# A change to a kernel

A Trainium2 kernel in raw Bass. Each change is traced through the code before it is run; then its result is given, and at the end why.

## The inputs

From the reference program:

~~~python
kernel_name = 'mk_prb_d1_jaxref_r8_66ae17'
_drawn_inputs = setup_inputs
def setup_inputs(seed: int=0):
    np.random.seed(seed)
    _w = jnp.asarray
    def _L0_attn_setup():
        import jax, jax.numpy as jnp
        import numpy as np
        HIDDEN = 256
        HEADS = 16
        HEAD_DIM = HIDDEN // HEADS
        NEG = -10000000000.0
        key = jax.random.key(seed)
        k1, k2, k3 = jax.random.split(key, 3)
        x = jax.random.normal(k1, (2, 256, HIDDEN), dtype=jnp.float32)
        w_qkv = jax.random.normal(k2, (HIDDEN, 3 * HIDDEN), dtype=jnp.float32) / np.sqrt(HIDDEN)
        w_out = jax.random.normal(k3, (HIDDEN, HIDDEN), dtype=jnp.float32) / np.sqrt(HIDDEN)
        return {'x': x, 'w_qkv': w_qkv, 'w_out': w_out}
    _L0_attn_in = _L0_attn_setup()
    def _L0_ffn_setup():
        import jax, jax.numpy as jnp
        import numpy as np
        BF16 = jnp.bfloat16
        E4M3 = jnp.float8_e4m3fn
        FEATURES = 256
        HIDDEN = 1024
        B, S = (4, 256)
        def _qdot(x, w, out_dtype=BF16):
            return jnp.dot(x.astype(E4M3), w.astype(E4M3), preferred_element_type=out_dtype)
        key = jax.random.key(seed)
        k1, k2, k3 = jax.random.split(key, 3)
        x = jax.random.normal(k1, (B, S, FEATURES), dtype=BF16)
        w_gating = jax.random.normal(k2, (2, FEATURES, HIDDEN), dtype=jnp.float32) / np.sqrt(FEATURES)
        w_linear = jax.random.normal(k3, (HIDDEN, FEATURES), dtype=jnp.float32) / np.sqrt(HIDDEN)
        return {'x': x, 'w_gating': w_gating, 'w_linear': w_linear}
    _L0_ffn_in = _L0_ffn_setup()
    _d = {'L0_attn_x': _L0_attn_in['x'], 'L0_attn_w_qkv': _L0_attn_in['w_qkv'], 'L0_attn_w_out': _L0_attn_in['w_out'], 'L0_ffn_w_gating': _L0_ffn_in['w_gating'], 'L0_ffn_w_linear': _L0_ffn_in['w_linear']}
    _x0 = _d['L0_attn_x']
    _d['L0_attn_x'] = jax.random.normal(jax.random.fold_in(jax.random.key(seed), 1), (16, 256, 256), dtype=_x0.dtype)
    del _x0
    return _d
def setup_inputs(seed=0):
    import zlib
    import numpy as np
    out = dict(_drawn_inputs(seed))
    spreads = {}
    factors = {}
    for name, (base, spread) in spreads.items():
        noise = np.random.default_rng([zlib.crc32(name.encode()), seed]).standard_normal(out[name].shape)
        drawn = base * np.exp(spread * noise) if base else spread * noise
        out[name] = jnp.asarray(drawn.astype(out[name].dtype))
    for name, factor in factors.items():
        out[name] = (out[name] * factor).astype(out[name].dtype)
    return out
~~~

## The kernel

This version passes the check below. Parts that the changes do not touch are left out, as marked.

~~~python
from contextlib import ExitStack
import concourse.bass as bass
from concourse import mybir
F32 = mybir.dt.float32
F32R = mybir.dt.float32r
BF16 = mybir.dt.bfloat16
FP8 = mybir.dt.float8e4
ALU = mybir.AluOpType
ACT = mybir.ActivationFunctionType
AXIS_X = mybir.AxisListType.X
P = 128
EPS = 1e-5
MASKED = -1e30
def attention_ffn(nc, x, w_qkv, w_out, w_gating, w_linear, out):
    B, S, D = x.shape
    H = 16
    DH = D // H
    HID = w_linear.shape[0]
    KD = D // P
    TILES = B * S // P
    CT = 4
    C = CT * P
    CHUNKS = TILES // CT
    J = HID // P
    QT = S // P
# ... lines 26 to 28 left out
    GROUPS = 4
    LAST = B - 1
# ... lines 31 to 37 left out
    xt_store = nc.dram_tensor("xt_store", (B, P, 2 * KD, S), F32, kind="Internal").ap()
    ctx = ExitStack()
    with ctx:
# ... lines 41 to 44 left out
        xres = sb("xres", [P, TILES, D], F32)
        stack = [sb(f"stack{i}", [P, PAIRS, QT, 2, P], F32R) for i in range(NB)]
        arena = sb("arena", [P, UNITS, 2, 512], F32)
        wg_raw = arena[:, :, :, :].rearrange("p n e b -> p (n e b)")[:, 0:2 * KD * HID].rearrange("p (g k n) -> p g k n", g=2, k=KD)
        wl_raw = arena[:, :, :, :].rearrange("p n e b -> p (n e b)")[:, 2 * KD * HID:2 * KD * HID + J * D].rearrange("p (j n) -> p j n", j=J)
        w_raw = sb("w_raw", [P, KD, 4 * D], F32)
        wq_part = sb("wq_part", [P, 2, KD, 4 * D], F32R)
        wg8 = sb("wg8", [P, 2, KD, HID], FP8)
        wl8 = sb("wl8", [P, J, D], FP8)
        xn = sb("xn", [P, CT, D], F32)
        xt_part = sb("xt_part", [P, 2, KD, C], F32R)
        x8 = sb("x8", [P, 2, KD, C], FP8)
        gate = sb("gate", [P, 2, C], BF16)
        act8 = sb("act8", [P, 2, J, C], FP8)
        ffn = sb("ffn", [P, 2, 2, D], BF16)
# ... lines 60 to 67 left out
        xs = [sb(f"xs{i}", [P, 2, KD, S], F32R) for i in range(2)]
        qk_part = sb("qk_part", [P, 2, QT, 4, P], F32R)
        spare = qk_part[0:2 * DH, 0, 0, :, :].bitcast(F32).rearrange("p (t a) s -> p t a s", a=2)
        v_aug = [sb(f"v_aug{i}", [P, QT, H, 2 * DH], F32) for i in range(3)]
        row_max = sb("row_max", [P, 2, 32], F32)
        max_rows = sb("max_rows", [P, 2, 32], F32)
        y = [w_raw[:, 0, i * QT * D:(i + 1) * QT * D].rearrange("p (t d) -> p t d", t=QT) for i in range(2)]
        causal = sb("causal", [P, QT, P], BF16)
# ... lines 76 to 81 left out
        ps = ctx.enter_context(nc.psum_tensor("ps", [P, 8, 512], F32))
        gate_ps, up_ps, xt_ps = [ps[:, i, :] for i in (0, 1)], [ps[:, i, :] for i in (2, 3)], [ps[:, i, :] for i in (4, 5)]
        max_ps, misc = ps[:, 3:6, :], ps[:, 6:8, :]
        down_ps = [misc[:, 0, :], misc[:, 1, :]]
        x0_in = [sem(f"x0_in{i}") for i in range(2)]
        x_in = [sem(f"x_in{i}") for i in range(CHUNKS - 1)]
# ... lines 88 to 94 left out
        xt_ready, xt_hi, x8_done, xt_lo, xt_stored = sem("xt_ready"), sem("xt_hi"), sem("x8_done"), sem("xt_lo"), sem("xt_stored")
        gate_ready, up_ready, gelu_done, act_done = sem("gate_ready"), sem("up_ready"), sem("gelu_done"), sem("act_done")
        down_ready, ffn_done, residual_done = sem("down_ready"), sem("ffn_done"), sem("residual_done")
# ... lines 98 to 100 left out
        qk_lo = [sem(f"qk_lo{i}") for i in range(2)]
# ... lines 102 to 107 left out
        exp_ready, exp_done = sem("exp_ready"), sem("exp_done")
        p_masked = [sem(f"p_masked{i}") for i in range(2)]
        pv_ready, o_by_q_done = sem("pv_ready"), sem("o_by_q_done")
        den_done, o_norm_done = sem("den_done"), sem("o_norm_done")
        ot_ready, ot_hi, ot_lo, ot_used = sem("ot_ready"), sem("ot_hi"), sem("ot_lo"), sem("ot_used")
        y_copied, y_done, y_summed = sem("y_copied"), sem("y_done"), sem("y_summed")
# ... lines 114 to 117 left out
        def qk_bank(b, u):
            return ps[:, 4 + u, :] if b == 0 else misc[:, u, :]
        def v_bank(b):
            return ps[:, 4, :] if b == 0 else misc[:, 0 if b <= 2 else 1, :]
# ... lines 122 to 127 left out
        def has(b):
            return 0 <= b < B
        def turned(b, c):
            return 2 * b + c + 1
        def pv_bank(b, c):
            if 2 * b + c == 2 * LAST + 1:
                return ps[:, 5, :]
            return misc[:, 1 if 2 * b + c >= 2 * LAST - 1 else 0, :]
        def out_bank(b):
            return ps[:, 3, :] if b == LAST else ps[:, 4, :] if b == LAST - 1 else misc[:, 0, :]
# ... lines 138 to 140 left out
        def _(sp):
            def load_x(c, n, done):
                sp.dma_start(xres[:, c * CT:(c + n) * CT, :], x_tiles[:, c * CT:(c + n) * CT, :]).then_inc(done, 16)
            for i in range(2):
                half = slice(i * CT // 2, (i + 1) * CT // 2)
                sp.dma_start(xres[:, half, :], x_tiles[:, half, :]).then_inc(x0_in[i], 16)
# ... lines 147 to 156 left out
            def store_xt(c):
                sp.wait_ge(xt_lo, KD * (c + 1))
# ... lines 159 to 163 left out
            sp.dma_start(w_raw[:, :, 0:3 * D], w_qkv.rearrange("(k p) n -> p k n", p=P)).then_inc(wq_in, 16)
            sp.dma_start(w_raw[:, :, 3 * D:4 * D], w_out.rearrange("(k p) n -> p k n", p=P)).then_inc(wq_in, 16)
            load_x(4, 1, x_in[3])
            def load_ahead(c):
                if c + 4 < CHUNKS:
# ... lines 169 to 175 left out
            for c in range(1, CHUNKS - 2):
                store_xt(c)
                load_ahead(c)
            def load_xs(b):
                if b >= 2:
                    sp.wait_ge(v_ready, b - 1)
                if b == 2:
                    sp.wait_ge(xt_stored, 16 * B)
                sp.dma_start(xs[b % 2][:, :, :, :].rearrange("p a k s -> p (a k) s").bitcast(F32),
                             xt_store[b]).then_inc(xs_in[b % 2], 16)
            def fill_stack(b, g):
                sp.wait_ge(qk_lo[g], b + 1)
                if b >= NB:
                    sp.wait_ge(exp_ready, 2 * (GROUPS * (b - NB) + 2 * (g + 1)))
# ... lines 190 to 198 left out
            def store_y(b):
                sp.wait_ge(*((y_summed, b - LAST + 3) if b >= LAST - 2 else (y_done, b + 1)))
                sp.dma_start(out_tiles[b], y[b % 2][:, :, :]).then_inc(y_stored[b % 2], 16)
            sp.wait_ge(xt_stored, 16 * (B - 4))
            load_xs(0)
            load_xs(1)
            store_xt(CHUNKS - 2)
            store_xt(CHUNKS - 1)
# ... lines 207 to 212 left out
            for s in range(B + 3):
                if has(s - 1) and s < B:
                    place_max(s - 1, 1)
                if s >= 1 and has(s + 1):
                    fill_stack(s + 1, 0)
                    fill_stack(s + 1, 1)
                if has(s):
# ... lines 220 to 222 left out
                if has(s + 3):
                    load_xs(s + 3)
                if has(s - 3):
                    store_y(s - 3)
            for i in range(2):
                sp.wait_ge(y_stored[i], 16 * (B // 2))
        @block.gpsimd
        def _(pool):
# ... lines 231 to 241 left out
            def find_rstd(c):
                pool.wait_ge(stats_done, c + 1)
                settled(pool)
                nc.gpsimd.tensor_scalar(var_eps[:], mean_var[:, :, 1], EPS, None, ALU.add).then_inc(eps_added, 1)
# ... lines 246 to 249 left out
            def normalize(c, i):
                pool.wait_ge(rstd_done, c + 1)
                pool.wait_ge(xt_ready, KD * c)
                return nc.gpsimd.tensor_scalar(xn[:, i, :], xres[:, c * CT + i, :], mean_var[:, i, 0:1], rstd[:, i:i + 1],
# ... lines 254 to 256 left out
            def add_ffn(c, i):
                pool.wait_ge(ffn_done, 2 * c + i + 1)
                t = c * CT + 2 * i
                nc.gpsimd.tensor_tensor(xres[:, t:t + 2, :], xres[:, t:t + 2, :], ffn[:, i], ALU.add).then_inc(residual_done, 1)
            def split_wq(i):
                cols = slice(i * D, (i + 1) * D)
                pool.wait_ge(wq_hi_done, i + 1)
                for k in range(KD):
                    last = nc.gpsimd.tensor_tensor(by_row(wq_part[:, 1, k, cols], i), by_head(w_raw[:, k, cols], i),
                                                   by_row(wq_part[:, 0, k, cols].bitcast(F32), i), ALU.subtract)
                last.then_inc(wq_split, 1)
            def make_masks():
# ... lines 269 to 273 left out
                for half in range(2):
                    part = above[64 * half:64 * half + 64, :]
                    last = nc.gpsimd.affine_select(part, part, pattern=[[-1, 64]], compare_op=ALU.is_ge,
                                                   fill=MASKED, base=0, channel_multiplier=1)
                    link(last)
# ... lines 279 to 282 left out
            def make_spare():
                link(nc.gpsimd.memset(spare[:, :, :, :], 0.0))
                for u in range(2):
                    for row, t, side, first, many, value in ((0, 0, 0, 0, 64, MASKED), (0, 0, 1, 64, 64, 1.0), (1, 1, 0, 0, 64, MASKED),
                                                             (1, 1, 1, 64, 64, 1.0), (DH - 1, 0, 1, 0, P, -1.0), (DH - 1, 1, 1, 0, P, -1.0)):
                        part = spare[:, t, side, first:first + many]
                        last = nc.gpsimd.affine_select(part, part, pattern=[[0, many]], compare_op=ALU.not_equal, fill=value,
                                                       base=-(DH * u + row), channel_multiplier=1)
                        if u == 0 or row < DH - 1 or t == 0:
                            link(last)
                last.then_inc(spare_made, 1)
            make_masks()
            for c in range(CHUNKS):
                if c >= 2:
                    add_ffn(c - 2, 1)
                if c + 2 < CHUNKS:
                    find_rstd(c + 2)
                if c == 0:
# ... lines 301 to 310 stand in the diff
                    split_wq(c - 2)
            add_ffn(CHUNKS - 2, 1)
            def mask(b, c, ii):
                h = GROUPS * b + 2 * c + ii
                pool.wait_ge(exp_done, 2 * h + 1)
                width = 2 * P if ii else P
# ... lines 317 to 319 left out
                pool.wait_ge(exp_done, 2 * h + 2)
# ... lines 321 to 323 left out
            def split_ot(b, c):
                pool.wait_ge(ot_hi, 2 * b + c + 1)
                nc.gpsimd.tensor_tensor(ot_part[b % 2][:, 1, c, :], ot_raw[:, c, :], ot_part[b % 2][:, 0, c, :].bitcast(F32),
                                        ALU.subtract).then_inc(ot_lo, 1)
            def add_x(b):
                pool.wait_ge(y_copied, b + 1)
                nc.gpsimd.tensor_tensor(y[b % 2][:, :, :], y[b % 2][:, :, :], xres[:, b * QT:(b + 1) * QT, :], ALU.add).then_inc(y_done, 1)
            mask(0, 0, 0)
            mask(0, 0, 1)
            mask(0, 1, 0)
# ... lines 334 to 341 stand in the diff
                    split_ot(s - 2, 0)
                    mask(s - 1, 1, 0)
                    split_ot(s - 2, 1)
                    continue
                if has(s - 3):
                    add_x(s - 3)
                mask(s - 1, 1, 0)
                split_ot(s - 2, 0)
# ... lines 350 to 360 stand in the diff
                return xres[:, bass.ds(c * CT + i, 1), :].rearrange("p a d -> p (a d)")
            def find_stats(c, i):
                if c == 0 and i % 2 == 0:
                    dve.wait_ge(x0_in[i // 2], 16)
                elif i == 0:
                    dve.wait_ge(x_in[c - 1], 16)
# ... lines 367 to 369 left out
            def aggregate(c):
                dve.wait_ge(stats_step, c + 1)
                settled(dve)
                for i in range(CT):
                    last = nc.vector.bn_aggr(mean_var[:, i, :], stats[:, i, :])
                last.then_inc(stats_done, 1)
            def normalize(c, i):
                if i == 0:
                    dve.wait_ge(rstd_done, c + 1)
                    if c != 0:
                        dve.wait_ge(xt_ready, KD * c)
# ... lines 381 to 384 left out
            def split_xt(c, k):
                dve.wait_ge(xt_hi, KD * c + k + 1)
                nc.vector.tensor_tensor(xt_part[:, 1, k, :], xt_ps[k][:], xt_part[:, 0, k, :].bitcast(F32),
                                        ALU.subtract).then_inc(xt_lo, 1)
# ... lines 389 to 391 left out
            for i in range(CT):
                find_stats(0, i)
            aggregate(0)
            for i in range(CT):
                normalize(0, i)
            dve.wait_ge(wg_in[0], 16)
# ... lines 398 to 405 stand in the diff
                                        qk_part[:, g, :, QHI:KLO, :].bitcast(F32), ALU.subtract).then_inc(qk_lo[g], 1)
            def multiply(c, j):
                dve.wait_ge(gelu_done, J * c + j + 1)
                dve.wait_ge(up_ready, J * c + j + 1)
                settled(dve)
                nc.vector.tensor_tensor(act8[:, c % 2, j, :], up_ps[j % 2][:], gate[:, j % 2, :], ALU.mult, saturate=False).then_inc(act_done, 1)
            for j in range(J):
                multiply(0, j)
                if j == 0:
                    aggregate(1)
                if j == 1:
                    dve.wait_ge(wg_in[1], 16)
# ... lines 418 to 425 stand in the diff
            aggregate(2)
            for j in range(J):
                multiply(1, j)
                if j in (0, 1):
                    split_xt(1, j)
                if j == 2:
                    for i in range(2):
                        normalize(2, i)
                if 3 <= j <= 4:
                    for i in range(2):
# ... lines 436 to 449 stand in the diff
                    if c + 2 < CHUNKS and j in (2, 3):
                        for i in range(2):
                            find_stats(c + 2, 2 * (j - 2) + i)
                    if c + 2 < CHUNKS and j == 4:
                        aggregate(c + 2)
                    if c + 1 < CHUNKS and j in (4, 6):
                        split_xt(c + 1, j // 2 - 2)
                    if c + 2 < CHUNKS and j >= 6:
# ... lines 458 to 464 stand in the diff
                heads, width = (2, 2 * P) if ii else (4, P)
                to = row_max[:, c, 0:2 * PAIRS].rearrange("p (u h t) -> p t u h", t=QT, u=2)
                nc.vector.tensor_reduce(to[:, ii, :, 4 - heads:4], max_ps[:, 0:2, :].rearrange("p e (h k) -> p e h k", k=width),
                                        axis=AXIS_X, op=ALU.max).then_inc(max_done, 1)
                dve.wait_ge(max_ready, 2 * g + 2)
                for i in range(2):
                    col = PAIRS * ii + QT * i + 1
                    last = nc.vector.tensor_tensor_reduce(
                        masked[:, i, :], max_ps[:, 2, i * 2 * P:(i + 1) * 2 * P],
                        causal[:, :, :].rearrange("p a k -> p (a k)"), 1.0, -3e38,
                        ALU.add, ALU.max, row_max[:, c, col:col + 1])
                last.then_inc(max_done, 1)
            def turn_max(b, c):
                dve.wait_ge(max_done, 2 * (GROUPS * b + 2 * (c + 1)))
# ... lines 479 to 483 left out
            def o_to_rows(b, c):
                dve.wait_ge(pv_ready, 2 * b + c + 1)
                nc.vector.transpose(o_by_q, pv_bank(b, c)).then_inc(o_by_q_done, 1)
            def normalize_o(b, c):
                done = 2 * b + c + 1
                o = o_by_q.rearrange("p (k e) -> p k e", e=2 * DH)
                dve.wait_ge(o_by_q_done, done)
                nc.vector.reciprocal(r_den[:, :], o[:, :, DH]).then_inc(den_done, 1)
                dve.wait_ge(den_done, done)
                nc.vector.tensor_tensor(o_norm[:, :].rearrange("p (k u d) -> p u k d", u=2, d=DH),
                                        o.rearrange("p (u k) e -> p u k e", u=2)[:, :, :, 0:DH],
                                        r_den[:, :].rearrange("p (u k) -> p u k", u=2).unsqueeze(3).broadcast_to([P, 2, S // 32, DH]),
                                        ALU.mult).then_inc(o_norm_done, 1)
                dve.wait_ge(o_norm_done, done)
                if b >= 1:
                    dve.wait_ge(ot_lo, done - 2)
                nc.vector.transpose(ot_raw[:, c, :], o_norm[:, :]).then_inc(ot_ready, 1)
            def round_o(b, c):
                dve.wait_ge(ot_ready, 2 * b + c + 1)
                dve.wait_ge(ot_lo, 2 * b + c)
                dve.wait_ge(ot_used, 2 * b + c - 3)
                nc.vector.tensor_copy(ot_part[b % 2][:, 0, c, :], ot_raw[:, c, :]).then_inc(ot_hi, 1)
            def split_o(b, c):
                dve.wait_ge(ot_hi, 2 * b + c + 1)
                dve.wait_ge(ot_lo, 2 * b + c)
                nc.vector.tensor_tensor(ot_part[b % 2][:, 1, c, :], ot_raw[:, c, :], ot_part[b % 2][:, 0, c, :].bitcast(F32),
                                        ALU.subtract).then_inc(ot_lo, 1)
            def sum_y(b):
                dve.wait_ge(ot_used, 2 * b + 2)
                dve.wait_ge(y_stored[b % 2], 16 * (b // 2))
# ... lines 514 to 519 stand in the diff
            find_max(0, 1, 0)
            split_qk(2, 0)
            find_max(0, 1, 1)
            turn_max(0, 1)
            find_max(1, 0, 0)
            split_qk(2, 1)
            find_max(1, 0, 1)
# ... lines 527 to 530 left out
            for s in range(2, B):
                o_to_rows(s - 2, 0)
                find_max(s, 0, 0)
                normalize_o(s - 2, 0)
                if has(s + 1):
                    split_qk(s + 1, 0)
                    split_qk(s + 1, 1)
                find_max(s, 0, 1)
                turn_max(s, 0)
                o_to_rows(s - 2, 1)
                find_max(s, 1, 0)
# ... lines 542 to 559 stand in the diff
            def cast_x(c, k):
                act.wait_ge(xt_ready, KD * c + k + 1)
                settled(act)
                nc.scalar.copy(x8[:, c % 2, k, :], xt_ps[k][:], saturate=False).then_inc(x8_done, 1)
            def round_xt(c, k):
                if c >= 1 and k == 0:
                    act.wait_ge(xt_stored, 16 * (C // S) * c)
                nc.scalar.copy(xt_part[:, 0, k, :], xt_ps[k][:]).then_inc(xt_hi, 1)
            def gelu(c, j):
                act.wait_ge(gate_ready, J * c + j + 1)
                if J * c + j >= 2:
                    act.wait_ge(act_done, J * c + j - 1)
                nc.scalar.activation(gate[:, j % 2, :], gate_ps[j % 2][:], ACT.Gelu_apprx_tanh).then_inc(gelu_done, 1)
            def copy_ffn(c, i):
# ... lines 574 to 580 stand in the diff
                cols = slice(i * D, (i + 1) * D)
                for k in range(KD):
                    last = nc.scalar.copy(by_row(wq_part[:, 0, k, cols], i), by_head(w_raw[:, k, cols], i))
                last.then_inc(wq_hi_done, 1)
            def copy_qk(b, g):
                act.wait_ge(qk_ready[g], b + 1)
                if b == 0:
                    act.wait_ge(stack_spare, 16 * NB)
                if b >= 1:
                    act.wait_ge(stacked[g], 48 * b)
                made = qk_bank(b, g).rearrange("p (a t s) -> p t a s", a=2, t=QT)
                nc.scalar.copy(qk_part[:, g, :, QHI:KLO, :], made).then_inc(qk_hi[g], 1)
            def evacuate_v(b):
# ... lines 594 to 598 left out
                nc.scalar.copy(v_aug[b % 3][:, :, :, 0:DH], v_bank(b).rearrange("p (t h d) -> p t h d", t=QT, h=H)).then_inc(v_done, 1)
            def exponent(b, c, ii):
                h = GROUPS * b + 2 * c + ii
# ... lines 602 to 604 left out
                nc.scalar.activation(arena[:, 3 * c + 2 * ii, :, :], exp_banks(b, ii)[:, 0:2, :], ACT.Exp).then_inc(exp_done, 1)
                act.wait_ge(exp_ready, 2 * h + 2)
                nc.scalar.activation(arena[:, 3 * c + 1, ii, :], exp_banks(b, ii)[:, 2, :], ACT.Exp).then_inc(exp_done, 1)
            def round_ot(b, c):
                act.wait_ge(ot_ready, 2 * b + c + 1)
                if b == 0:
                    act.wait_ge(xt_stored, 16 * B)
                else:
                    if b >= 2:
                        act.wait_ge(ot_used, 2 * b + c - 3)
                nc.scalar.copy(ot_part[b % 2][:, 0, c, :], ot_raw[:, c, :]).then_inc(ot_hi, 1)
            def copy_y(b):
                act.wait_ge(ot_used, 2 * b + 2)
                if b >= 2:
                    act.wait_ge(y_stored[b % 2], 16 * (b // 2))
                nc.scalar.copy(y[b % 2][:, :, :], out_bank(b).rearrange("p (t d) -> p t d", t=QT)).then_inc(y_copied, 1)
# ... lines 621 to 628 stand in the diff
                act.wait_ge(wl_in, 16)
                nc.scalar.copy(wl8[:, rows, :], wl_raw[:, rows, :], saturate=False).then_inc(wl_cast, 1)
            for j in range(J):
                gelu(0, j)
                if j == 2:
                    half = slice(HID // 2, HID)
                    act.wait_ge(wg_in[1], 16)
                    nc.scalar.copy(wg8[:, 0, :, half], wg_raw[:, 0, :, half], saturate=False).then_inc(wg_cast[1], 1)
                if j in (3, 4):
                    cast_wl(j - 3)
                if j == 5:
                    cast_x(1, 0)
                    cast_x(1, 1)
                if j >= 6:
                    cast_wl(j - 4)
# ... lines 644 to 655 stand in the diff
                        copy_ffn(c - 1, 0)
                    if 2 <= c <= 5 and j == 2:
                        round_wq(c - 2)
                    if c == CHUNKS - 1 and j in (0, 2):
# ... lines 660 to 668 stand in the diff
            evacuate_v(1)
            copy_qk(2, 0)
            copy_qk(2, 1)
            evacuate_v(2)
            exponent(0, 0, 0)
            exponent(0, 0, 1)
            exponent(0, 1, 0)
            for s in range(2, B):
                exponent(s - 2, 1, 1)
                if has(s + 1):
# ... lines 679 to 686 stand in the diff
                    evacuate_v(s + 1)
                if has(s - 3):
                    copy_y(s - 3)
                round_ot(s - 2, 0)
                exponent(s - 1, 1, 0)
                round_ot(s - 2, 1)
            exponent(LAST - 1, 1, 1)
            exponent(LAST, 0, 0)
# ... lines 695 to 700 stand in the diff
        def _(pe):
            def transpose_x(c, k):
                if k == 0:
                    pe.wait_ge(xn_done, c + 1)
                if 1 <= c <= 2 and k == 0:
                    pe.wait_ge(xn_by_pool, c)
                if c >= 1:
                    pe.wait_ge(xt_lo, KD * (c - 1) + k + 1)
                for i in range(CT):
                    last = nc.tensor.transpose(xt_ps[k][:, i * P:(i + 1) * P], xn[:, i, k * P:(k + 1) * P], ident[:])
                last.then_inc(xt_ready, 1)
            pe.wait_ge(consts, 1)
            def keep_warm(n):
                for i in range(n):
                    nc.tensor.transpose(gate_ps[1][:, 0:P], ident[:], ident[:])
# ... lines 716 to 722 stand in the diff
                if c == 0 and j == J // 2:
                    pe.wait_ge(wg_cast[1], 2)
                if j == 0:
                    pe.wait_ge(x8_done, KD * (c + 1))
                if J * c + j >= 2:
                    pe.wait_ge(gelu_done, J * c + j - 1)
                    settled(pe)
                for k in range(KD):
                    last = nc.tensor.matmul(gate_ps[j % 2][:], wg8[:, 0, k, j * P:(j + 1) * P], x8[:, c % 2, k, :],
                                            start=(k == 0), stop=(k == KD - 1))
                last.then_inc(gate_ready, 1)
                if J * c + j >= 2:
                    pe.wait_ge(act_done, J * c + j - 1)
                    settled(pe)
                for k in range(KD):
                    last = nc.tensor.matmul(up_ps[j % 2][:], wg8[:, 1, k, j * P:(j + 1) * P], x8[:, c % 2, k, :],
                                            start=(k == 0), stop=(k == KD - 1))
                last.then_inc(up_ready, 1)
            def down(c, piece):
                i, t, late = piece // 4, piece // 2 % 2, piece % 2
                if piece < 2:
                    pe.wait_ge(act_done, J * c + J // 2 * (piece + 1))
                if c == 0 and piece < 2:
                    pe.wait_ge(wl_cast, 2 * (piece + 1))
# ... lines 747 to 754 stand in the diff
            TERMS = [(a, z, kt) for a, z in ((0, 0), (0, 1), (1, 0)) for kt in range(KD)]
            def project_qk(b, u):
                if u == 0:
                    pe.wait_ge(xs_in[b % 2], 16 * (b // 2 + 1))
                for s in range(2):
                    col = s * D + u * P
                    for i, (a, z, kt) in enumerate(TERMS):
                        last = nc.tensor.matmul(qk_bank(b, u)[:, s * S:(s + 1) * S], wq_part[:, a, kt, col:col + P],
                                                xs[b % 2][:, z, kt, :], start=(i == 0), stop=(i == len(TERMS) - 1))
                last.then_inc(qk_ready[u], 1)
            def project_v(b):
                for t in range(QT):
                    for i, (a, z, kt) in enumerate(TERMS):
                        last = nc.tensor.matmul(v_bank(b)[:, t * D:(t + 1) * D], xs[b % 2][:, z, kt, t * P:(t + 1) * P],
                                                wq_part[:, a, kt, 2 * D:3 * D], start=(i == 0), stop=(i == len(TERMS) - 1))
                last.then_inc(v_ready, 1)
            for c in range(CHUNKS):
                for j in range(J):
                    gate_up(c, j)
                    if c >= 1:
                        down(c - 1, j)
                    for k in range(KD):
                        if c + 1 < CHUNKS and j == turn_places(c)[k]:
                            transpose_x(c + 1, k)
                    if c == CHUNKS - 1 and j == 0:
                        pe.wait_ge(wq_split, 4)
                        pe.wait_ge(xt_lo, KD * CHUNKS)
                        project_qk(0, 0)
                    if c == CHUNKS - 1 and j == 2:
                        project_qk(0, 1)
# ... lines 785 to 793 stand in the diff
                nc.tensor.matmul(max_ps[:, bank, :].rearrange("p (h k) -> p h k", k=width)[:, :, first:first + 64],
                                 pick[rows, i, :], above[rows, :].unsqueeze(1).broadcast_to([64, heads, 64]),
                                 start=(i == 0), stop=False, skip_group_check=True)
            def scores(maxima, exps):
                if maxima:
                    b, c, ii = maxima
                    g = GROUPS * b + 2 * c + ii
# ... lines 801 to 809 left out
                    for i in range(heads):
                        for u in range(2):
                            rows = slice(64 * u, 64 * u + ROW)
                            last = nc.tensor.matmul(max_ps[:, u, i * width:(i + 1) * width],
# ... lines 814 to 816 left out
                    last.then_inc(max_ready, 1)
                if exps:
                    eb, ec, ei = exps
                    h = GROUPS * eb + 2 * ec + ei
# ... lines 821 to 823 left out
                    if eb == LAST and ei == 0:
                        pe.wait_ge(*((max_done, 2 * GROUPS * B) if ec == 0 else (exp_done, 2 * h - 3)))
                    elif h >= 1:
                        pe.wait_ge(exp_done, 2 * h - (3 if eb == LAST else 1))
                    heads, width, kt = (2, 2 * P, 0) if ei else (4, P, 1)
                    for i in range(heads):
                        for u in range(2):
                            rows = slice(64 * u, 64 * u + ROW + 1)
                            last = nc.tensor.matmul(exp_banks(eb, ei)[:, u, i * width:(i + 1) * width],
                                                    est[rows, 4 * ec + 4 - heads + i, kt, 1, :],
                                                    est[rows, 4 * ec + 4 - heads + i, kt:QT, 0, :],
                                                    start=True, stop=True)
                    last.then_inc(exp_ready, 1)
                if maxima and g >= 1:
                    pe.wait_ge(max_done, 2 * g)
                if exps and eb == LAST:
                    pe.wait_ge(exp_done, 2 * h - 2)
                elif exps and h >= 1:
                    pe.wait_ge(exp_done, 2 * h)
# ... lines 843 to 856 left out
            def times_v(b, c):
                va = v_aug[b % 3]
                pe.wait_ge(p_masked[c], GROUPS * (b + 1))
                if c == 0:
                    pe.wait_ge(v_done, b + 1)
                for u in range(2):
                    for kt in range(QT):
                        for i in range(HG):
                            if kt == 0:
                                cols = arena[:, 3 * c + 1 + i // 2, u, i % 2 * S:(i % 2 + 1) * S]
                            else:
                                cols = arena[:, 3 * c, u, i * P:(i + 1) * P]
                            last = nc.tensor.matmul(pv_bank(b, c)[32 * i:32 * i + 32, u * S + kt * P:(u + 1) * S],
                                                    va[:, kt, 2 * (HG * c + i) + u, :], cols,
                                                    start=(kt == 0), stop=(kt == QT - 1), tile_position=(0, 32 * i),
                                                    skip_group_check=True)
                last.then_inc(pv_ready, 1)
            def project_out(b, c):
                pe.wait_ge(ot_lo, 2 * b + c + 1)
                for t in range(QT):
                    for i, (a, z) in enumerate(((0, 0), (0, 1), (1, 0))):
                        last = nc.tensor.matmul(out_bank(b)[:, t * D:(t + 1) * D], ot_part[b % 2][:, z, c, t * P:(t + 1) * P],
                                                wq_part[:, a, c, 3 * D:4 * D], start=(c == t == i == 0), stop=(c == 1 and i == 2),
                                                skip_group_check=True)
                last.then_inc(ot_used, 1)
            def project_last(c):
                for z, waits in ((0, ot_hi), (1, ot_lo)):
                    pe.wait_ge(waits, 2 * LAST + c + 1)
                    for t in range(QT):
                        for a in range(2 - z):
                            last = nc.tensor.matmul(out_bank(LAST)[:, t * D:(t + 1) * D], ot_part[LAST % 2][:, z, c, t * P:(t + 1) * P],
# ... lines 888 to 893 stand in the diff
            pe.wait_ge(qk_lo[1], 1)
            scores((0, 0, 0), None)
            pe.wait_ge(ffn_done, 2 * (CHUNKS - 1))
            project_qk(1, 1)
            scores((0, 0, 1), None)
            pe.wait_ge(qk_lo[0], 2)
# ... lines 900 to 902 left out
            project_qk(2, 0)
            scores((0, 1, 1), None)
            pe.wait_ge(qk_lo[1], 2)
            project_qk(2, 1)
            scores((1, 0, 0), None)
            pe.wait_ge(qk_lo[0], 3)
            project_v(2)
            scores((1, 0, 1), (0, 0, 0))
            pe.wait_ge(qk_lo[1], 3)
            for i in range(6):
                nc.tensor.transpose(misc[:, 1, 0:P], ident[:], ident[:])
# ... lines 914 to 916 left out
            times_v(0, 0)
            for s in range(2, B):
                scores((s, 0, 0), (s - 2, 1, 1))
                if has(s + 1):
                    pe.wait_ge(o_by_q_done, turned(s - 2, 0))
                    project_qk(s + 1, 0)
                    pe.wait_ge(v_done, s + 1)
                    project_qk(s + 1, 1)
# ... lines 925 to 934 stand in the diff
                    pe.wait_ge(qk_lo[1], s + 2)
                    project_v(s + 1)
                if has(s - 3):
                    pe.wait_ge(o_by_q_done, turned(s - 2, 1))
                    for c in range(2):
                        project_out(s - 3, c)
                scores((s, 1, 1), (s - 1, 1, 0))
                pe.wait_ge(*((y_copied, s - 2) if s >= 3 else (o_by_q_done, turned(s - 2, 1))))
                times_v(s - 1, 0)
            scores(None, (LAST - 1, 1, 1))
            scores(None, (LAST, 0, 0))
            scores(None, (LAST, 0, 1))
            pe.wait_ge(v_done, B)
# ... lines 948 to 959 stand in the diff
                project_last(c)
_INS = ["L0_attn_x", "L0_attn_w_qkv", "L0_attn_w_out", "L0_ffn_w_gating", "L0_ffn_w_linear"]
_OUTS = [((16, 256, 256), "float32")]
def kernel(**inputs):
    import numpy as _np
    import concourse.bacc as _bacc
# ... lines 966 to 980 left out
~~~

## The check

Each version is built for the chip and then run in the instruction-level simulator with its race detector on. The run must end, and the outputs must be finite and agree with the reference within bounds. A version can fail by a data race, a semaphore race, a deadlock, NaN or inf, wrong values, a read of memory that it has not written, or a refusal by the build. The simulator fills memory that was never written with NaN and refuses most reads of bytes that still belong to an earlier tile.

## Change 1, to the kernel above

~~~diff
--- before.py
+++ after.py
@@ -301,10 +301,9 @@
                     normalize(2, 2)
                     normalize(2, 3).then_inc(xn_by_pool, 1)
                 if c == 1:
-                    make_spare()
-                if c == 1:
                     pool.wait_ge(wq_in, 32)
                     nc.gpsimd.tensor_scalar(w_raw[:, :, 0:D], w_raw[:, :, 0:D], Q_SCALE, None, ALU.mult).then_inc(wq_scaled, 1)
+                    make_spare()
                 if c >= 1:
                     add_ffn(c - 1, 0)
                 if 2 <= c <= 5:
@@ -334,8 +333,7 @@
             for s in range(2, B):
                 mask(s - 2, 1, 1)
                 if s == LAST:
-                    for i in range(2):
-                        add_ffn(CHUNKS - 1, i)
+                    add_ffn(CHUNKS - 1, 0)
                 mask(s - 1, 0, 0)
                 mask(s - 1, 0, 1)
                 if s == LAST:
@@ -350,11 +348,12 @@
                 split_ot(s - 2, 1)
             mask(LAST - 1, 1, 1)
             mask(LAST, 0, 0)
-            add_x(LAST - 3)
             mask(LAST, 0, 1)
             mask(LAST, 1, 0)
             mask(LAST, 1, 1)
+            split_ot(LAST - 1, 1)
             split_ot(LAST, 0)
+            add_ffn(CHUNKS - 1, 1)
         @block.vector
         def _(dve):
             def tile(c, i):
@@ -398,8 +397,11 @@
             for i in range(2):
                 part = slice(i * HID // 4, (i + 1) * HID // 4)
                 nc.vector.tensor_copy(wg8[:, :, :, part], wg_raw[:, :, :, part], saturate=False).then_inc(wg_cast[0], 1)
+            dve.wait_ge(xt_ready, 2)
+            nc.vector.tensor_copy(x8[:, 0, 1, :], xt_ps[1][:], saturate=False).then_inc(x8_done, 1)
             for i in range(CT):
                 find_stats(1, i)
+            split_xt(0, 0)
             def split_qk(b, g):
                 dve.wait_ge(qk_hi[g], b + 1)
                 nc.vector.tensor_tensor(qk_part[:, g, :, QLO:KLO + 1:3, :], qk_bank(b, g).rearrange("p (a t s) -> p t a s", a=2, t=QT),
@@ -418,8 +420,9 @@
                     half = slice(HID // 2, HID)
                     nc.vector.tensor_copy(wg8[:, 1, :, half], wg_raw[:, 1, :, half], saturate=False).then_inc(wg_cast[1], 1)
                 if j in (2, 3):
-                    split_xt(0, j - 2)
                     normalize(1, j - 2)
+                if j == 3:
+                    split_xt(0, 1)
                 if j >= J - 2:
                     for i in range(2):
                         find_stats(2, 2 * (j - J + 2) + i)
@@ -436,14 +439,13 @@
                         find_stats(3, 2 * (j - 3) + i)
                 if j == 5:
                     aggregate(3)
-                if j == 6:
-                    split_xt(2, 0)
                 if j == 7:
                     normalize(3, 0)
-            split_xt(2, 1)
             for c in range(2, CHUNKS):
                 for j in range(J):
                     multiply(c, j)
+                    if c == 2 and j < KD:
+                        split_xt(2, j)
                     if c + 1 < CHUNKS and j <= 1:
                         for i in (((1, 2), (3,)) if c == 2 else ((2,), (3,)))[j]:
                             normalize(c + 1, i)
@@ -458,7 +460,6 @@
                         normalize(c + 2, j - 6)
                     if c == CHUNKS - 1 and j in (1, 3):
                         split_qk(0, j // 2)
-            split_qk(1, 0)
             def find_max(b, c, ii):
                 g = GROUPS * b + 2 * c + ii
                 dve.wait_ge(max_ready, 2 * g + 1)
@@ -514,6 +515,7 @@
                 nc.vector.tensor_tensor(y[b % 2][:, :, :], out_bank(b).rearrange("p (t d) -> p t d", t=QT),
                                         xres[:, b * QT:(b + 1) * QT, :], ALU.add).then_inc(y_summed, 1)
             find_max(0, 0, 0)
+            split_qk(1, 0)
             split_qk(1, 1)
             find_max(0, 0, 1)
             turn_max(0, 0)
@@ -542,18 +544,24 @@
                 normalize_o(s - 2, 1)
                 find_max(s, 1, 1)
                 turn_max(s, 1)
-            for c in range(2):
-                o_to_rows(LAST - 1, c)
-                normalize_o(LAST - 1, c)
-                round_o(LAST - 1, c)
-                split_o(LAST - 1, c)
+            o_to_rows(LAST - 1, 0)
+            normalize_o(LAST - 1, 0)
+            round_o(LAST - 1, 0)
+            split_o(LAST - 1, 0)
+            dve.wait_ge(y_done, LAST - 3)
+            dve.wait_ge(y_copied, LAST - 2)
+            nc.vector.tensor_tensor(y[(LAST - 3) % 2][:, :, :], y[(LAST - 3) % 2][:, :, :],
+                                    xres[:, (LAST - 3) * QT:(LAST - 2) * QT, :], ALU.add).then_inc(y_done, 1)
+            o_to_rows(LAST - 1, 1)
+            normalize_o(LAST - 1, 1)
             o_to_rows(LAST, 0)
             normalize_o(LAST, 0)
-            sum_y(LAST - 2)
             o_to_rows(LAST, 1)
             normalize_o(LAST, 1)
+            sum_y(LAST - 2)
             split_o(LAST, 1)
             sum_y(LAST - 1)
+            dve.wait_ge(residual_done, 2 * CHUNKS)
             sum_y(LAST)
         @block.scalar
         def _(act):
@@ -574,7 +582,7 @@
                 act.wait_ge(down_ready, 2 * c + i + 1)
                 if c >= 1:
                     act.wait_ge(residual_done, 2 * c + i - 1)
-                nc.scalar.copy(ffn[:, i], down_ps[i].rearrange("p (t d) -> p t d", t=2)).then_inc(ffn_done, 1)
+                nc.scalar.copy(ffn[:, i], (misc[:, 0, :] if c == CHUNKS - 1 else down_ps[i]).rearrange("p (t d) -> p t d", t=2)).then_inc(ffn_done, 1)
             def round_wq(i):
                 if i == 0:
                     act.wait_ge(wq_scaled, 1)
@@ -621,8 +629,9 @@
             act.wait_ge(consts, 1)
             nc.scalar.activation(gate[:, 1, 0:4], ident[:, 0:4], ACT.Gelu_apprx_tanh)
             cast_x(0, 0)
-            cast_x(0, 1)
             round_xt(0, 0)
+            act.wait_ge(xt_ready, 2)
+            act.wait_ge(x8_done, 2)
             round_xt(0, 1)
             def cast_wl(i):
                 rows = slice(2 * i, 2 * i + 2)
@@ -644,12 +653,13 @@
             for c in range(1, CHUNKS):
                 for j in range(J):
                     gelu(c, j)
-                    if c == 1 and j < KD:
-                        round_xt(1, j)
+                    if c <= 2 and j < KD:
+                        round_xt(c, j)
                     if c + 1 < CHUNKS and j - 1 in turn_places(c):
                         k = turn_places(c).index(j - 1)
                         cast_x(c + 1, k)
-                        round_xt(c + 1, k)
+                        if c >= 2:
+                            round_xt(c + 1, k)
                     if c >= 2 and j == 0:
                         copy_ffn(c - 2, 1)
                     if j == 4:
@@ -660,9 +670,8 @@
                         copy_qk(0, j // 2)
                     if c == CHUNKS - 1 and j == 4:
                         evacuate_v(0)
-                    if c == CHUNKS - 1 and j == 6:
-                        copy_qk(1, 0)
             copy_ffn(CHUNKS - 2, 1)
+            copy_qk(1, 0)
             copy_qk(1, 1)
             act.wait_ge(act_done, J * CHUNKS)
             nc.scalar.activation(gate[:, 1, 0:4], ident[:, 0:4], ACT.Exp)
@@ -679,8 +688,7 @@
                     copy_qk(s + 1, 0)
                     copy_qk(s + 1, 1)
                 else:
-                    for i in range(2):
-                        copy_ffn(CHUNKS - 1, i)
+                    copy_ffn(CHUNKS - 1, 0)
                 exponent(s - 1, 0, 0)
                 exponent(s - 1, 0, 1)
                 if has(s + 1):
@@ -695,6 +703,8 @@
             exponent(LAST, 0, 1)
             exponent(LAST, 1, 0)
             exponent(LAST, 1, 1)
+            copy_ffn(CHUNKS - 1, 1)
+            round_ot(LAST - 1, 1)
             round_ot(LAST, 0)
             round_ot(LAST, 1)
         @block.tensor
@@ -716,7 +726,7 @@
             keep_warm(WARM_UP)
             transpose_x(0, 0)
             transpose_x(0, 1)
-            keep_warm(12)
+            keep_warm(6)
             def gate_up(c, j):
                 if c == 0 and j in (0, 2):
                     pe.wait_ge(wg_cast[0], j // 2 + 1)
@@ -747,8 +757,9 @@
                 if c >= 1 and piece % 4 == 0:
                     pe.wait_ge(ffn_done, 2 * (c - 1) + i + 1)
                 tok = (2 * i + t) * P
+                bank = misc[:, 0, :] if c == CHUNKS - 1 else down_ps[i]
                 for j in range(J // 2 * late, J // 2 * (late + 1)):
-                    last = nc.tensor.matmul(down_ps[i][:, t * D:(t + 1) * D], act8[:, c % 2, j, tok:tok + P], wl8[:, j, :],
+                    last = nc.tensor.matmul(bank[:, t * D:(t + 1) * D], act8[:, c % 2, j, tok:tok + P], wl8[:, j, :],
                                             start=(j == 0), stop=(j == J - 1))
                 if piece % 4 == 3:
                     last.then_inc(down_ready, 1)
@@ -785,9 +796,6 @@
                     if c == CHUNKS - 1 and j == 4:
                         pe.wait_ge(qk_lo[0], 1)
                         project_v(0)
-                    if c == CHUNKS - 1 and j == 6:
-                        pe.wait_ge(ffn_done, 2 * (CHUNKS - 2) + 1)
-                        project_qk(1, 0)
             def put_mask(bank, rows, heads, i):
                 width = 512 // heads
                 first = width - P + 64 * i
@@ -888,6 +896,8 @@
                                                     wq_part[:, a, c, 3 * D:4 * D], start=(c == t == z == a == 0), stop=(c == z == 1),
                                                     skip_group_check=True)
                 last.then_inc(ot_used, 1)
+            pe.wait_ge(ffn_done, 2 * (CHUNKS - 2) + 1)
+            project_qk(1, 0)
             pe.wait_ge(act_done, J * CHUNKS)
             pe.wait_ge(spare_made, 1)
             pe.wait_ge(v_done, 1)
@@ -925,10 +935,10 @@
                 else:
                     pe.wait_ge(v_done, B)
                     pe.wait_ge(o_by_q_done, turned(s - 2, 0))
-                    for piece in range(J):
+                    for piece in range(J // 2):
                         down(CHUNKS - 1, piece)
                 scores((s, 0, 1), (s - 1, 0, 0))
-                pe.wait_ge(*((qk_lo[0], s + 2) if has(s + 1) else (ffn_done, 2 * CHUNKS)))
+                pe.wait_ge(*((qk_lo[0], s + 2) if has(s + 1) else (ffn_done, 2 * CHUNKS - 1)))
                 times_v(s - 2, 1)
                 scores((s, 1, 0), (s - 1, 0, 1))
                 if has(s + 1):
@@ -948,12 +958,16 @@
             times_v(LAST - 1, 1)
             scores(None, (LAST, 1, 0))
             scores(None, (LAST, 1, 1))
+            pe.wait_ge(o_by_q_done, turned(LAST - 1, 0))
+            for piece in range(J // 2, J):
+                down(CHUNKS - 1, piece)
             pe.wait_ge(o_by_q_done, turned(LAST - 1, 1))
             times_v(LAST, 0)
+            pe.wait_ge(exp_done, 2 * (GROUPS * B - 1))
+            times_v(LAST, 1)
+            pe.wait_ge(ffn_done, 2 * CHUNKS)
             for c in range(2):
                 project_out(LAST - 2, c)
-            pe.wait_ge(exp_done, 2 * (GROUPS * B - 1))
-            times_v(LAST, 1)
             for c in range(2):
                 project_out(LAST - 1, c)
             for c in range(2):
~~~

### Trace

1. The diff in order.
- Pool: `make_spare` goes after the `w_raw` scaling. `add_ffn(7, 1)` goes to the tail, `add_x(LAST - 3)` is removed, and `split_ot(LAST - 1, 1)` is added.
- Vector, start: it casts `x8[:, 0, 1, :]` from `xt_ps[1]`, and `split_xt(0, k)` and `split_xt(2, k)` move. `split_qk(1, 0)` follows `find_max(0, 0, 0)`.
- Vector, tail: it adds y for batch 12, drops round and split of (14,1), moves `sum_y(13)`, and waits on `residual_done`.
- Scalar: `copy_ffn(7, i)` reads `misc[:, 0, :]`. `cast_x(0, 1)` is gone, `round_xt(2, k)` moves to c = 2, `copy_qk(1, 0)` moves, and the tail gains `copy_ffn(7, 1)` and `round_ot(14, 1)`.
- Tensor: `keep_warm(6)`. `down(7, ...)` writes bank 6 in two halves, `project_qk(1, 0)` follows the chunk loop, and `project_out(13, c)` follows `times_v(15, 1)`.

2. Constants: B = 16, LAST = 15, TILES = 32, CHUNKS = 8, J = 8, KD = 2. `misc` is banks 6 and 7; `xt_ps` is banks 4 and 5.

3. Does `make_spare` now wait on something behind itself? It follows `wq_in` 32, whose two loads SP issues without a printed wait on `spare_made`. Some SP lines around them are left out; nothing printed closes a cycle.

4. Start, bank 4: scalar runs `cast_x(0, 0)` then `round_xt(0, 0)`, and vector's `split_xt(0, 0)` waits `xt_hi` 1. Bank 5: vector casts after `xt_ready` 2, scalar's `round_xt(0, 1)` waits `x8_done` 2, and `split_xt(0, 1)` waits `xt_hi` 2. The two readers of each bank are therefore separated, as the Trainium skill's PSUM page requires even for two reads.

5. Can `x8_done` 2 be met wrongly? Scalar adds one and vector adds one. Scalar's next increments, from `cast_x(1, k)`, come after its own wait for 2, so 2 means both halves are written. That wait also orders the later overwrite of `x8[:, 0, 1]` by `cast_x(2, 1)`. Vector's PSUM read into fp8 SBUF is a legal copy.

6. Is there a cycle at the start? Vector waits `xt_ready` 2 after `normalize(0, i)`, so PE can transpose. `split_xt(0, 1)` at j = 3 needs only `round_xt(0, 1)`. `transpose_x(1, k)` also needs `xn_done` 2, which comes no earlier than `normalize(1, 1)` at that same j = 3. PE has issued `gate_up(0, 3)` by then, so vector is not held.

7. Chunk 2. Scalar at c = 1 does only `cast_x(2, k)`. At c = 2, j = 0, `round_xt(2, 0)` waits `xt_stored` 64, the stores of chunks 0 and 1, and gives `xt_hi` 5; j = 1 gives 6. Vector's `split_xt(2, 0)` waits 5 and `split_xt(2, 1)` waits 6, giving `xt_lo` 5 and 6. `transpose_x(3, 0)` waits 5, so bank 4 is kept until then. `normalize(3, 3)` at j = 1 follows both splits, so PE cannot be past that transpose earlier. Then `round_xt(3, 0)` waits `xt_stored` 96, from `store_xt(2)` on `xt_lo` 6. A middle trip, c = 4, is unchanged. `load_ahead`'s body is left out.

8. `project_qk(1, 0)` writes bank 6. Its last reader, `copy_ffn(6, 0)`, is `ffn_done` 13, which is waited. Scalar runs `copy_ffn(6, 1)`, then both `copy_qk(1, g)`. Vector runs `find_max(0, 0, 0)` first: it needs `max_ready` from `scores((0, 0, 0), None)`, which needs `qk_lo` 1 only. PE then issues `project_qk(1, 1)` on `ffn_done` 14 before scores (0,0,1), so the vector splits can proceed. PE's wait for `qk_lo[0]` 2 precedes reuse of bank 6 by `project_v(1)`. No cycle.

9. Bank 6 at s = 15. `times_v(13, 0)` is released by `o_by_q_done` 27. Pieces 0 to 3 write it; piece 2's start clears bits after token half 0 has finished accumulating. `copy_ffn(7, 0)` gives `ffn_done` 15, waited before `times_v(13, 1)`. Then 28 precedes `project_out(12, c)`, and `y_copied` 13 precedes `times_v(14, 0)`.

10. Bank 6 in the tail. Pieces 4 to 7 wait `o_by_q_done` 29, so `o_to_rows(14, 0)` has read it. `copy_ffn(7, 1)` gives 16, waited before `project_out(13, c)`. `times_v(14, 1)` and `times_v(15, 0)` use bank 7, separated by 30; `times_v(15, 1)` uses bank 5 with the same `exp_done` 126 and `p_masked` 64. Nothing crosses.

11. The batch 12 sum: Pool's loop ends with `add_x(11)`, so `y_done` is 12. Vector waits 12 and `y_copied` 13, adds, and makes 13; `store_y(12)` waits 13. Are tiles 24 and 25 final? They come from `add_ffn(6, 0)`, `residual_done` 13. Scalar's `copy_ffn(7, 0)` waits 2*7 + 0 - 1 = 13 before `copy_y(12)`, so `y_copied` carries it.

12. Order of `ot_hi`: vector's round of (14,0) makes 29. Scalar's (14,1) waits `ot_ready` 30, raised later on vector, and makes 30; (15,0) and (15,1) make 31 and 32. Order of `ot_lo`: vector's split (14,0) makes 29, Pool's (14,1) waits `ot_hi` 30 and makes 30, Pool's (15,0) makes 31, and vector's `split_o(15, 1)` waits 31 and makes 32. Each threshold has one meaning.

13. Buffers: `normalize_o(15, 1)` overwrites `ot_raw[:, 1]` and waits `ot_lo` 32 - 2 = 30, Pool's read; that read followed scalar's through `ot_hi` 30. `round_ot(14, 1)` waits `ot_used` 26, the last use of batch 12's parts. `round_ot(15, 0)` waits 27, from `project_out(13, 0)`.

14. Does the tail cycle? PE issues all exponent scores before down pieces 4 to 7. Scalar's `copy_ffn(7, 1)` needs those pieces and `residual_done` 14. Pool masks need only exponents, so `p_masked` reaches 64; `times_v(15, c)` runs, then `project_out(13, c)` raises `ot_used` to 28. Vector's wait for `ot_lo` 30 needs scalar's round (14,1) and Pool, neither behind vector's later work. Vector's `sum_y(13)` needs 28, which PE reaches without it. Pool's final `add_ffn(7, 1)` follows `split_ot(15, 0)`, whose `ot_hi` 31 needs `ot_used` 27. All advance.

15. Late sums: `sum_y(14)` reads tiles 28 and 29 from `add_ffn(7, 0)`, which precedes Pool masks of (14,0), so `p_masked` and `ot_used` carry it. `sum_y(15)` reads 30 and 31, and `residual_done` 16 is waited. `y_stored` 96 and 112 protect both y buffers.

16. The riskiest new access is the handover of `ot_raw[:, 1]` to scalar and Pool; `dve.wait_ge(ot_lo, done - 2)` at 30 closes it. The reuse of bank 6 is closed by `ffn_done` 15 and 16. No fault is found on the printed lines; the remaining doubt is in SP lines left out. The forecast is a pass.

Verdict before the run: it passes the check (chance of passing: 86 in 100).

### Result

The version passed the check.

## Why change 1 passed

A near version failed with a data race:

~~~text
PsumBankConflict: PSUM bank conflict (core 0): Activation READ(ps) and the earlier PE WRITE(ps) both use PSUM bank 5, partitions 0-31, and nothing orders them: the earlier instruction is PE instruction #38 and engine Activation is only synchronized with PE instructions through #34.
Prior Instruction I-3151 :  PE Matmult out=[dt.float32@ps_set+2944:[[4096, 128], [1, 128]]] in=[dt.float32@ident_set:[[128, 128], [1, 128]], dt.float32@xn_set+896:[[1024, 128], [1, 128]]] start_tensor_calc=True stop_tensor_calc=True is_transpose=True tile_size=(128, 128) tile_position=(0, 0)  update:S[xt_ready]++1
[cut]
~~~

From that version to this one:

~~~diff
--- before.py
+++ after.py
@@ -631,4 +631,6 @@
             cast_x(0, 0)
             round_xt(0, 0)
+            act.wait_ge(xt_ready, 2)
+            act.wait_ge(x8_done, 2)
             round_xt(0, 1)
             def cast_wl(i):
~~~

`cast_x(0, 1)` used to make scalar wait for `xt_ready` 2 before `round_xt(0, 1)`. Change 1 moves that cast to vector. For c = 0, `round_xt` itself has no wait, so scalar would carry only `xt_ready` 1 from `cast_x(0, 0)`.

The near version has exactly this gap. Its message names `Activation READ(ps)` on PSUM bank 5 against PE instruction #38, while scalar is synchronized only through #34. The prior instruction reads `xn_set+896` and increments `xt_ready`: it is the last of the four transposes in `transpose_x(0, 1)`. #34 fits the last one of `transpose_x(0, 0)`. The reader is likely `round_xt(0, 1)`, since its own text is cut.

In this version `act.wait_ge(xt_ready, 2)` orders scalar after those transposes. `act.wait_ge(x8_done, 2)` also orders it after vector's `tensor_copy` from `xt_ps[1]`. Each engine adds one, and scalar's next increment comes later, so 2 needs both. As vector waited for `xt_ready` 2 itself, the second wait carries the PE order as well.

The rule is the PSUM skill page's: two engines on one bank and quadrant must be ordered, reads against reads included. The message confirms it for PE against scalar. The vector pair without a wait was not run separately.

On a chip. No chip run of this version is shown, and a pass in the simulator leaves that open.

The trace in hindsight. The forecast was right. Steps 4 and 5 decided it: they order the readers of bank 5 and count `x8_done`, though step 4 leaves `xt_ready` 2 on scalar unquoted.

Step 8 is false in "which needs `qk_lo` 1 only". Before `scores((0, 0, 0), None)` PE also waits for `act_done` 64, `spare_made` 1 and `v_done` 1. None depends on the moved `split_qk(1, 0)`, so the order stands.

Step 6 rested on the unseen `turn_places` and `xn_done` increments; steps 3 and 7 left SP lines open. The pass settles these doubts for the simulator.

To carry over. When an engine's PSUM read is moved to another engine, check whether that read's wait also protected a later read by the first engine, and require that the later read be ordered after the producer and that the two readers of one bank and quadrant be ordered; one wait can carry both, as `x8_done` 2 does here.
